# A change to a kernel

A Trainium2 kernel in raw Bass. Each change is traced through the code before it is run; then its result is given, and at the end why.

## The kernel

This version passes the check below.

~~~python
import concourse.bass as bass
from concourse import mybir
from contextlib import ExitStack
def product_network_kernel(
    nc: bass.Bass,
    r_inputs: bass.AP,
    tables: bass.AP,
    lin_w: bass.AP,
    lin_b: bass.AP,
    inner_w: bass.AP,
    w1: bass.AP,
    b1: bass.AP,
    w2: bass.AP,
    b2: bass.AP,
    out: bass.AP,
):
    fp32 = mybir.dt.float32
    fp32r = mybir.dt.float32r
    i32 = mybir.dt.int32
    u32 = mybir.dt.uint32
    ALU = mybir.AluOpType
    ACT = mybir.ActivationFunctionType
    AX_X = mybir.AxisListType.X
    B, F = r_inputs.shape
    _, V, E = tables.shape
    O = inner_w.shape[0]
    HID = w1.shape[1]
    P = 128
    TILES = B // P
    Q = 4
    EG = E // Q
    R = F * Q
    PARTS = 4
    K = PARTS * F
    OH = O // P
    BANK = 512
    GRP = BANK // P
    GRPS = EG // GRP
    STEP_COLS = 2 * BANK
    STEP_E = 2 * GRP
    CHUNKS = 4
    CH_STEPS = E // 2 // STEP_E
    STEPS = CHUNKS * CH_STEPS
    CH_COLS = CH_STEPS * STEP_COLS
    GATHER = 16 * F
    REGROUP = 16 * 2 * PARTS
    table_rows = tables.rearrange("f v e -> (f v) e")
    idx_dram = r_inputs.rearrange("(p t) f -> p (t f)", p=P)
    out_dram = out.rearrange("(p t) o -> p (t o)", p=P)
    lin_dram = lin_w.rearrange("(r g) o -> r g o", g=EG)
    ctx = ExitStack()
    with ctx:
        def sb(name, shape, dt=fp32):
            return ctx.enter_context(nc.sbuf_tensor(name, shape, dt))
        def sem(name):
            return ctx.enter_context(nc.semaphore(name))
        idx_raw = sb("idx_raw", [P, TILES * F], i32)
        idx_lim = sb("idx_lim", [P, TILES * F])
        idx_neg = sb("idx_neg", [P, TILES * F])
        idx_row = sb("idx_row", [P, TILES, F], u32)
        feat_row = sb("feat_row", [P, TILES * F], i32)
        idx_stage = sb("idx_stage", [P, 2, F], u32)
        emb = [sb(f"emb{s}", [P, F, E]) for s in range(2)]
        emb_hi = [sb(f"emb_hi{s}", [R, EG, P], fp32r) for s in range(2)]
        emb_lo = [sb(f"emb_lo{s}", [R, EG, P], fp32r) for s in range(2)]
        emb_parts = [sb(f"emb_parts{s}", [K, E, P], fp32r) for s in range(2)]
        squares = sb("squares", [P, CHUNKS, CH_COLS])
        part_sum = sb("part_sum", [P, CHUNKS, P])
        sq_sum = sb("sq_sum", [P, OH, P])
        lp = sb("lp", [P, 2, OH, P])
        hid = sb("hid", [HID + 1, 2, P])
        y_all = sb("y_all", [P, TILES])
        y_sig = sb("y_sig", [P, TILES])
        ident = sb("ident", [P, P])
        inner_sb = sb("inner_sb", [P, OH, F])
        inner_parts = sb("inner_parts", [P, OH, PARTS, F])
        innerT = sb("innerT", [K, OH, P], fp32r)
        lin_sb = squares[0:R, 0, :].rearrange("r (g o) -> r g o", o=O)
        linT = sb("linT", [P, 2, 2, OH, R])
        fold_hi = sb("fold_hi", [R, EG, HID], fp32r)
        fold_lo = sb("fold_lo", [R, EG, HID], fp32r)
        w1_sb = sb("w1_sb", [P, 2 * OH, HID])
        lin_b_sb = sb("lin_b_sb", [P, OH])
        b1_sb = sb("b1_sb", [HID, 1])
        hid_bias = sb("hid_bias", [HID, 1])
        w2_sb = sb("w2_sb", [HID + 1, 1])
        delta = [ctx.enter_context(nc.psum_tensor(f"delta{i}", [P, STEP_COLS], fp32)) for i in range(2)]
        turned = [ctx.enter_context(nc.psum_tensor(f"turned{i}", [P, BANK], fp32)) for i in range(2)]
        head = [ctx.enter_context(nc.psum_tensor(f"head{i}", [P, BANK], fp32)) for i in range(2)]
        pre_h = [head[s][0:HID, 0:P] for s in range(2)]
        y_ps = [head[s][:, P:P + 1] for s in range(2)]
        bias_ps = head[0][0:HID, 0:1]
        idx_loaded = sem("idx_loaded")
        inner_loaded = sem("inner_loaded")
        lin_loaded = sem("lin_loaded")
        small_loaded = sem("small_loaded")
        feat_ready = sem("feat_ready")
        ident_ready = sem("ident_ready")
        ident_zero = sem("ident_zero")
        idx_limited = sem("idx_limited")
        idx_based = sem("idx_based")
        rows_ready = sem("rows_ready")
        inner_high = sem("inner_high")
        inner_split = sem("inner_split")
        inner_turned = sem("inner_turned")
        innerT_ready = sem("innerT_ready")
        lin_turned = sem("lin_turned")
        linT_ready = sem("linT_ready")
        fold_done = sem("fold_done")
        fold_high = sem("fold_high")
        fold_ready = sem("fold_ready")
        bias_done = sem("bias_done")
        bias_ready = sem("bias_ready")
        ones_ready = sem("ones_ready")
        staged = sem("staged")
        gather_begun = sem("gather_begun")
        gathered = [sem(f"gathered{s}") for s in range(2)]
        tile_turned = sem("tile_turned")
        high_ready = sem("high_ready")
        low_ready = sem("low_ready")
        regrouped = [[sem(f"regrouped{s}_{m}") for m in range(2)] for s in range(2)]
        delta_done = sem("delta_done")
        squared = sem("squared")
        chunk_summed = sem("chunk_summed")
        half_summed = sem("half_summed")
        lp_ready = sem("lp_ready")
        linear_done = sem("linear_done")
        pre_h_done = sem("pre_h_done")
        hid_ready = sem("hid_ready")
        y_done = sem("y_done")
        y_kept = sem("y_kept")
        sig_ready = sem("sig_ready")
        out_stored = sem("out_stored")
        def count(j, s, each, more):
            return j * (2 * each) + (s * each + more)
        block = ctx.enter_context(nc.Block())
        @block.sync
        def _(sp):
            sp.dma_start(idx_raw[:, :], idx_dram).then_inc(idx_loaded, 16)
            sp.dma_start(inner_sb[:, :, :], inner_w.rearrange("(p h) f -> p h f", h=OH)).then_inc(inner_loaded, 16)
            sp.dma_start(w1_sb[:, :, :].rearrange("p (c h) n -> p c h n", h=OH),
                         w1.rearrange("(c p h) n -> p c h n", p=P, h=OH)).then_inc(small_loaded, 16)
            sp.dma_start(lin_b_sb[:, :], lin_b.rearrange("(p h) -> p h", h=OH)).then_inc(small_loaded, 16)
            sp.dma_start(b1_sb[:, :], b1.rearrange("(p o) -> p o", o=1)).then_inc(small_loaded, 16)
            sp.dma_start(w2_sb[0:HID, :], w2).then_inc(small_loaded, 16)
            sp.dma_start(w2_sb[HID:HID + 1, :], b2.rearrange("(p o) -> p o", o=1)).then_inc(small_loaded, 16)
            sp.dma_start(lin_sb[:, :, :], lin_dram).then_inc(lin_loaded, 16)
            def regroup_tile(j, s, first_use):
                sp.wait_ge(low_ready, count(j, s, GRPS, GRPS))
                if not first_use:
                    sp.wait_ge(delta_done, count(j, s, STEPS, -STEPS))
                for q in range(Q):
                    for part in range(PARTS):
                        src = (emb_hi, emb_lo)[part % 2][s]
                        sp.dma_start(emb_parts[s][part * F:(part + 1) * F, q * EG:(q + 1) * EG, :].bitcast(fp32),
                                     src[q::Q, :, :].bitcast(fp32)).then_inc(regrouped[s][q // 2], 16)
            regroup_tile(0, 0, True)
            regroup_tile(0, 1, True)
            with sp.Fori(1, TILES // 2) as j:
                regroup_tile(j, 0, False)
                regroup_tile(j, 1, False)
            sp.wait_ge(sig_ready, 1)
            sp.dma_start(out_dram, y_sig[:, :]).then_inc(out_stored, 16)
            sp.wait_ge(out_stored, 16)
        @block.gpsimd
        def _(pool):
            nc.gpsimd.iota(feat_row[:, :].rearrange("p (t f) -> p t f", f=F), [[0, TILES], [V, F]],
                           base=0, channel_multiplier=0).then_inc(feat_ready, 1)
            nc.gpsimd.memset(ident[:, :], 0.0).then_inc(ident_zero, 1)
            pool.wait_ge(ident_zero, 1)
            nc.gpsimd.affine_select(out=ident[:, :], in_=ident[:, :], compare_op=ALU.not_equal, fill=1.0,
                                    base=0, pattern=[[-1, P]], channel_multiplier=1).then_inc(ident_ready, 1)
            def gather_tile(j, s, first_use):
                pool.wait_ge(staged, count(j, s, 1, 1))
                if not first_use:
                    pool.wait_ge(tile_turned, count(j, s, GRPS, -GRPS))
                pool.sem_inc(gather_begun, 1)
                for f in range(F):
                    nc.gpsimd.indirect_dma_start(
                        emb[s][:, f, :], None, table_rows,
                        bass.IndirectOffsetOnAxis(ap=idx_stage[:, s, f:f + 1], axis=0)).then_inc(gathered[s], 16)
            gather_tile(0, 0, True)
            gather_tile(0, 1, True)
            with pool.Fori(1, TILES // 2) as j:
                gather_tile(j, 0, False)
                gather_tile(j, 1, False)
        @block.tensor
        def _(pe):
            pe.wait_ge(ident_ready, 1)
            pe.wait_ge(inner_split, 1)
            for h in range(OH):
                last = nc.tensor.transpose(turned[0][0:K, h * P:(h + 1) * P],
                                           inner_parts[:, h, :, :].rearrange("p c f -> p (c f)"), ident[:, :])
            last.then_inc(inner_turned, 1)
            pe.wait_ge(small_loaded, 16 * 5)
            for h in range(OH):
                last = nc.tensor.matmul(bias_ps, w1_sb[:, h, :], lin_b_sb[:, h:h + 1],
                                        start=(h == 0), stop=(h == OH - 1))
            last.then_inc(bias_done, 1)
            pe.wait_ge(lin_loaded, 16)
            def fold_products(i):
                pe.wait_ge(linT_ready, i + 1)
                for g in range(2):
                    for h in range(OH):
                        nc_last = nc.tensor.matmul(head[1][0:R, (2 * i + g) * HID:(2 * i + g + 1) * HID],
                                                   linT[:, i % 2, g, h, :], w1_sb[:, h, :],
                                                   start=(h == 0), stop=(h == OH - 1))
                nc_last.then_inc(fold_done, 1)
            for i in range(EG // 2):
                if i >= 2:
                    pe.wait_ge(linT_ready, i - 1)
                for g in range(2):
                    for h in range(OH):
                        c = (g * OH + h) * P
                        last = nc.tensor.transpose(delta[i % 2][:, c:c + R],
                                                   lin_sb[:, 2 * i + g, h::OH], ident[0:R, 0:R])
                last.then_inc(lin_turned, 1)
                if i >= 1:
                    fold_products(i - 1)
            fold_products(EG // 2 - 1)
            pe.wait_ge(fold_ready, 1)
            pe.wait_ge(bias_ready, 1)
            pe.wait_ge(innerT_ready, 1)
            def turn_tile(j, s):
                pe.wait_ge(gathered[s], (j + 1) * GATHER)
                for k in range(GRPS):
                    if k >= 2:
                        pe.wait_ge(low_ready, count(j, s, GRPS, k - 1))
                    for g in range(GRP):
                        last = nc.tensor.transpose(
                            turned[k % 2][0:R, g * P:(g + 1) * P],
                            emb[s][:, :, :].rearrange("p f e -> p (f e)")[:, k * GRP + g::EG], ident[:, :])
                    last.then_inc(tile_turned, 1)
            def delta_step(j, s, step):
                chunk, e0 = step // CH_STEPS, step % CH_STEPS * STEP_E
                m, h = chunk // OH, chunk % OH
                if step % (OH * CH_STEPS) == 0:
                    pe.wait_ge(regrouped[s][m], (j + 1) * REGROUP)
                if step >= 2:
                    pe.wait_ge(squared, count(j, s, STEPS, step - 1))
                for i in range(2):
                    e = m * E // 2 + e0 + i * GRP
                    last = nc.tensor.matmul(delta[step % 2][:, i * BANK:(i + 1) * BANK], innerT[:, h, :],
                                            emb_parts[s][:, e:e + GRP, :].rearrange("k e b -> k (e b)"),
                                            start=True, stop=True)
                last.then_inc(delta_done, 1)
            def linear_part(s, g):
                for part, (w, x) in enumerate(((fold_lo, emb_lo), (fold_lo, emb_hi), (fold_hi, emb_lo),
                                               (fold_hi, emb_hi))):
                    last = nc.tensor.matmul(pre_h[s], w[:, g, :], x[s][:, g, :],
                                            start=(g == 0 and part == 0), stop=False)
                return last
            def finish_lp(j, s):
                pe.wait_ge(lp_ready, count(j, s, OH, OH))
                for h in range(OH):
                    last = nc.tensor.matmul(pre_h[s], w1_sb[:, OH + h, :], lp[:, s, h, :],
                                            start=False, stop=(h == OH - 1))
                last.then_inc(pre_h_done, 1)
            def finish_y(j, s):
                pe.wait_ge(hid_ready, count(j, s, 1, 1))
                nc.tensor.matmul(y_ps[s], hid[:, s, :], w2_sb[:, :], start=True, stop=True).then_inc(y_done, 1)
            def tile(j, s, before):
                turn_tile(j, s)
                for step in range(STEPS):
                    delta_step(j, s, step)
                    last = linear_part(s, step)
                    if step == STEPS - 1:
                        last.then_inc(linear_done, 1)
                    if before is not None and step == 4:
                        finish_lp(*before)
                    if before is not None and step == 8:
                        finish_y(*before)
            tile(0, 0, None)
            tile(0, 1, (0, 0))
            with pe.Fori(1, TILES // 2) as j:
                tile(j, 0, (j - 1, 1))
                tile(j, 1, (j, 0))
            finish_lp(TILES // 2 - 1, 1)
            finish_y(TILES // 2 - 1, 1)
        @block.scalar
        def _(act):
            act.wait_ge(inner_turned, 1)
            nc.scalar.copy(innerT[:, :, :].rearrange("k h o -> k (h o)"),
                           turned[0][0:K, 0:OH * P]).then_inc(innerT_ready, 1)
            for i in range(EG // 2):
                act.wait_ge(lin_turned, i + 1)
                if i >= 2:
                    act.wait_ge(fold_done, i - 1)
                nc.scalar.copy(linT[:, i % 2, :, :, :].rearrange("p g h c -> p (g h) c"),
                               delta[i % 2][:, 0:2 * OH * P].rearrange("p (n c) -> p n c", c=P)[:, :, 0:R]).then_inc(linT_ready, 1)
            def keep_turned(j, s, k):
                act.wait_ge(tile_turned, count(j, s, GRPS, k + 1))
                nc.scalar.copy(emb_hi[s][:, k * GRP:(k + 1) * GRP, :].rearrange("r g b -> r (g b)"),
                               turned[k % 2][0:R, :]).then_inc(high_ready, 1)
            def square_step(j, s, step, first_tile):
                chunk = step // CH_STEPS
                act.wait_ge(delta_done, count(j, s, STEPS, step + 1))
                if not first_tile and step % CH_STEPS == 0:
                    act.wait_ge(chunk_summed, count(j, s, CHUNKS, chunk + 1 - CHUNKS))
                c = step % CH_STEPS * STEP_COLS
                nc.scalar.activation(squares[:, chunk, c:c + STEP_COLS], delta[step % 2][:, :],
                                     ACT.Square).then_inc(squared, 1)
            def root(j, s, h):
                act.wait_ge(half_summed, count(j, s, OH, h + 1))
                nc.scalar.activation(lp[:, s, h, :], sq_sum[:, h, :], ACT.Sqrt).then_inc(lp_ready, 1)
            def tile(j, s, before, first_use):
                if not first_use:
                    act.wait_ge(linear_done, count(j, s, 1, -1))
                for k in range(GRPS):
                    keep_turned(j, s, k)
                if before is not None:
                    root(*before, OH - 1)
                for step in range(STEPS):
                    square_step(j, s, step, before is None)
                    if step == STEPS - 2:
                        if not first_use:
                            act.wait_ge(pre_h_done, count(j, s, 1, -1))
                        root(j, s, 0)
            tile(0, 0, None, True)
            tile(0, 1, (0, 0), True)
            with act.Fori(1, TILES // 2) as j:
                tile(j, 0, (j - 1, 1), False)
                tile(j, 1, (j, 0), False)
            root(TILES // 2 - 1, 1, OH - 1)
            act.wait_ge(y_kept, TILES)
            nc.scalar.activation(y_sig[:, :], y_all[:, :], ACT.Sigmoid).then_inc(sig_ready, 1)
        @block.vector
        def _(dve):
            dve.wait_ge(idx_loaded, 16)
            nc.vector.tensor_scalar(idx_lim[:, :], idx_raw[:, :], -V, V - 1, ALU.max, ALU.min).then_inc(idx_limited, 1)
            dve.wait_ge(idx_limited, 1)
            nc.vector.tensor_scalar(idx_neg[:, :], idx_lim[:, :], 0, V, ALU.is_lt, ALU.mult).then_inc(idx_based, 1)
            dve.wait_ge(idx_based, 1)
            nc.vector.tensor_tensor(idx_lim[:, :], idx_lim[:, :], idx_neg[:, :], ALU.add).then_inc(idx_based, 1)
            dve.wait_ge(idx_based, 2)
            dve.wait_ge(feat_ready, 1)
            nc.vector.tensor_tensor(idx_row[:, :, :].rearrange("p t f -> p (t f)"), idx_lim[:, :],
                                    feat_row[:, :], ALU.add).then_inc(rows_ready, 1)
            dve.wait_ge(rows_ready, 1)
            for s in range(2):
                nc.vector.tensor_copy(idx_stage[:, s, :], idx_row[:, s, :]).then_inc(staged, 1)
            nc.vector.memset(hid[HID:HID + 1, :, :], 1.0).then_inc(ones_ready, 1)
            dve.wait_ge(inner_loaded, 16)
            for part in range(2):
                last = nc.vector.tensor_copy(inner_parts[:, :, part, :].bitcast(fp32r), inner_sb[:, :, :])
            last.then_inc(inner_high, 1)
            dve.wait_ge(inner_high, 1)
            for part in range(2, PARTS):
                last = nc.vector.tensor_tensor(inner_parts[:, :, part, :], inner_sb[:, :, :], inner_parts[:, :, 0, :],
                                               ALU.subtract)
            last.then_inc(inner_split, 1)
            dve.wait_ge(bias_done, 1)
            nc.vector.tensor_tensor(hid_bias[:, :], bias_ps, b1_sb[:, :], ALU.add).then_inc(bias_ready, 1)
            dve.wait_ge(fold_done, EG // 2)
            nc.vector.tensor_copy(fold_hi[:, :, :].rearrange("r g n -> r (g n)"),
                                  head[1][0:R, 0:EG * HID]).then_inc(fold_high, 1)
            dve.wait_ge(fold_high, 1)
            nc.vector.tensor_tensor(fold_lo[:, :, :].rearrange("r g n -> r (g n)"), head[1][0:R, 0:EG * HID],
                                    fold_hi[:, :, :].bitcast(fp32).rearrange("r g n -> r (g n)"),
                                    ALU.subtract).then_inc(fold_ready, 1)
            dve.wait_ge(bias_ready, 1)
            def sum_chunk(j, s, chunk, first_tile):
                dve.wait_ge(squared, count(j, s, STEPS, CH_STEPS * (chunk + 1)))
                nc.vector.tensor_reduce(part_sum[:, chunk, :], squares[:, chunk, :].rearrange("p (e b) -> p b e", b=P),
                                        AX_X, ALU.add).then_inc(chunk_summed, 1)
                if chunk >= OH:
                    h = chunk - OH
                    dve.wait_ge(chunk_summed, count(j, s, CHUNKS, chunk + 1))
                    if not first_tile:
                        dve.wait_ge(lp_ready, count(j, s, OH, h + 1 - OH))
                    nc.vector.tensor_tensor(sq_sum[:, h, :], part_sum[:, h, :], part_sum[:, chunk, :],
                                            ALU.add).then_inc(half_summed, 1)
            def relu(j, s):
                dve.wait_ge(pre_h_done, count(j, s, 1, 1))
                nc.vector.tensor_scalar(hid[0:HID, s, :], pre_h[s], hid_bias[:, :], 0.0,
                                        ALU.add, ALU.max).then_inc(hid_ready, 1)
            def keep_y(j, s):
                dve.wait_ge(y_done, count(j, s, 1, 1))
                nc.vector.tensor_copy(y_all[:, bass.ds(count(j, s, 1, 0), 1)], y_ps[s]).then_inc(y_kept, 1)
            def split_turned(j, s, k):
                dve.wait_ge(high_ready, count(j, s, GRPS, k + 1))
                cols = slice(k * GRP, (k + 1) * GRP)
                nc.vector.tensor_tensor(emb_lo[s][:, cols, :].rearrange("r g b -> r (g b)"), turned[k % 2][0:R, :],
                                        emb_hi[s][:, cols, :].bitcast(fp32).rearrange("r g b -> r (g b)"),
                                        ALU.subtract).then_inc(low_ready, 1)
            def tile(j, s, before, stage_next):
                for k in range(GRPS):
                    split_turned(j, s, k)
                if stage_next:
                    dve.wait_ge(gathered[s], (j + 1) * GATHER)
                    nc.vector.tensor_copy(idx_stage[:, s, :],
                                          idx_row[:, bass.ds(count(j, s, 1, 2), 1), :].rearrange("p t f -> p (t f)")
                                          ).then_inc(staged, 1)
                for chunk in range(CHUNKS):
                    sum_chunk(j, s, chunk, before is None)
                    if chunk == 1 and before is not None:
                        relu(*before)
                    if chunk == 2 and before is not None:
                        keep_y(*before)
            tile(0, 0, None, True)
            tile(0, 1, (0, 0), True)
            with dve.Fori(1, TILES // 2 - 1) as j:
                tile(j, 0, (j - 1, 1), True)
                tile(j, 1, (j, 0), True)
            last_pair = TILES // 2 - 1
            tile(last_pair, 0, (last_pair - 1, 1), False)
            tile(last_pair, 1, (last_pair, 0), False)
            relu(last_pair, 1)
            keep_y(last_pair, 1)
_INS = ['r_inputs', 'L0_rec_tables', 'L0_rec_lin_w', 'L0_rec_lin_b', 'L0_rec_inner_w',
        'L0_rec_w1', 'L0_rec_b1', 'L0_rec_w2', 'L0_rec_b2']
_OUTS = [((2048, 1), 'float32')]
def kernel(**inputs):
    import numpy as _np
    import concourse.bacc as _bacc
    from concourse import mybir as _mybir
    from concourse.bass_utils import run_bass_kernel_spmd as _run
    nc = _bacc.Bacc("TRN2", target_bir_lowering=False, num_devices=1)
    arrays, args = {}, []
    for name in _INS:
        a = _np.ascontiguousarray(inputs[name])
        arrays[f"in_{name}_dram"] = a
        args.append(nc.dram_tensor(f"in_{name}_dram", a.shape, _mybir.dt.from_np(a.dtype), kind="ExternalInput").ap())
    for i, (shape, dtype) in enumerate(_OUTS):
        dt = _mybir.dt.from_np(_np.dtype(dtype))
        args.append(nc.dram_tensor(f"out_{i}_dram", shape, dt, kind="ExternalOutput").ap())
    product_network_kernel(nc, *args)
    r = _run(nc, [arrays], core_ids=[0])
    return r.results[0]["out_0_dram"]
~~~

## The check

Each version is built for the chip and then run in the instruction-level simulator with its race detector on. The run must end, and the outputs must be finite and agree with the reference within bounds. A version can fail by a data race, a semaphore race, a deadlock, NaN or inf, wrong values, a read of memory that it has not written, or a refusal by the build. The simulator fills memory that was never written with NaN and refuses most reads of bytes that still belong to an earlier tile.

## Change 1, to the kernel above

~~~diff
--- before.py
+++ after.py
@@ -42,8 +42,13 @@
     CH_STEPS = E // 2 // STEP_E
     STEPS = CHUNKS * CH_STEPS
     CH_COLS = CH_STEPS * STEP_COLS
+    LAST = TILES // 2 - 1
     GATHER = 16 * F
-    REGROUP = 16 * 2 * PARTS
+    REGROUP = 16 * PARTS
+    TURN_AT = 8
+    ROOT_AT = 4
+    LP_AT = 6
+    Y_AT = 10
     table_rows = tables.rearrange("f v e -> (f v) e")
     idx_dram = r_inputs.rearrange("(p t) f -> p (t f)", p=P)
     out_dram = out.rearrange("(p t) o -> p (t o)", p=P)
@@ -118,7 +123,7 @@
         tile_turned = sem("tile_turned")
         high_ready = sem("high_ready")
         low_ready = sem("low_ready")
-        regrouped = [[sem(f"regrouped{s}_{m}") for m in range(2)] for s in range(2)]
+        regrouped = [[sem(f"regrouped{s}_{q}") for q in range(Q)] for s in range(2)]
         delta_done = sem("delta_done")
         squared = sem("squared")
         chunk_summed = sem("chunk_summed")
@@ -153,7 +158,7 @@
                     for part in range(PARTS):
                         src = (emb_hi, emb_lo)[part % 2][s]
                         sp.dma_start(emb_parts[s][part * F:(part + 1) * F, q * EG:(q + 1) * EG, :].bitcast(fp32),
-                                     src[q::Q, :, :].bitcast(fp32)).then_inc(regrouped[s][q // 2], 16)
+                                     src[q::Q, :, :].bitcast(fp32)).then_inc(regrouped[s][q], 16)
             regroup_tile(0, 0, True)
             regroup_tile(0, 1, True)
             with sp.Fori(1, TILES // 2) as j:
@@ -231,12 +236,13 @@
                             turned[k % 2][0:R, g * P:(g + 1) * P],
                             emb[s][:, :, :].rearrange("p f e -> p (f e)")[:, k * GRP + g::EG], ident[:, :])
                     last.then_inc(tile_turned, 1)
-            def delta_step(j, s, step):
+            def delta_step(j, s, step, first_tile):
                 chunk, e0 = step // CH_STEPS, step % CH_STEPS * STEP_E
                 m, h = chunk // OH, chunk % OH
-                if step % (OH * CH_STEPS) == 0:
-                    pe.wait_ge(regrouped[s][m], (j + 1) * REGROUP)
-                if step >= 2:
+                q, first_e = divmod(m * E // 2 + e0, EG)
+                if h == 0 and first_e == 0:
+                    pe.wait_ge(regrouped[s][q], (j + 1) * REGROUP)
+                if step >= 2 or not first_tile:
                     pe.wait_ge(squared, count(j, s, STEPS, step - 1))
                 for i in range(2):
                     e = m * E // 2 + e0 + i * GRP
@@ -251,7 +257,7 @@
                                             start=(g == 0 and part == 0), stop=False)
                 return last
             def finish_lp(j, s):
-                pe.wait_ge(lp_ready, count(j, s, OH, OH))
+                pe.wait_ge(lp_ready, count(j, s, 1, 1))
                 for h in range(OH):
                     last = nc.tensor.matmul(pre_h[s], w1_sb[:, OH + h, :], lp[:, s, h, :],
                                             start=False, stop=(h == OH - 1))
@@ -259,24 +265,29 @@
             def finish_y(j, s):
                 pe.wait_ge(hid_ready, count(j, s, 1, 1))
                 nc.tensor.matmul(y_ps[s], hid[:, s, :], w2_sb[:, :], start=True, stop=True).then_inc(y_done, 1)
-            def tile(j, s, before):
-                turn_tile(j, s)
+            def tile(j, s, before, after, first_use=False):
                 for step in range(STEPS):
-                    delta_step(j, s, step)
+                    if before is not None and step == LP_AT:
+                        finish_lp(*before)
+                    if before is not None and step == Y_AT:
+                        finish_y(*before)
+                    if after is not None and step == TURN_AT:
+                        turn_tile(*after)
+                    delta_step(j, s, step, before is None)
+                    if step == 0 and not first_use:
+                        pe.wait_ge(y_kept, count(j, s, 1, -1))
                     last = linear_part(s, step)
-                    if step == STEPS - 1:
-                        last.then_inc(linear_done, 1)
-                    if before is not None and step == 4:
-                        finish_lp(*before)
-                    if before is not None and step == 8:
-                        finish_y(*before)
-            tile(0, 0, None)
-            tile(0, 1, (0, 0))
-            with pe.Fori(1, TILES // 2) as j:
-                tile(j, 0, (j - 1, 1))
-                tile(j, 1, (j, 0))
-            finish_lp(TILES // 2 - 1, 1)
-            finish_y(TILES // 2 - 1, 1)
+                last.then_inc(linear_done, 1)
+            turn_tile(0, 0)
+            tile(0, 0, None, (0, 1), first_use=True)
+            tile(0, 1, (0, 0), (1, 0), first_use=True)
+            with pe.Fori(1, LAST) as j:
+                tile(j, 0, (j - 1, 1), (j, 1))
+                tile(j, 1, (j, 0), (j + 1, 0))
+            tile(LAST, 0, (LAST - 1, 1), (LAST, 1))
+            tile(LAST, 1, (LAST, 0), None)
+            finish_lp(LAST, 1)
+            finish_y(LAST, 1)
         @block.scalar
         def _(act):
             act.wait_ge(inner_turned, 1)
@@ -288,10 +299,13 @@
                     act.wait_ge(fold_done, i - 1)
                 nc.scalar.copy(linT[:, i % 2, :, :, :].rearrange("p g h c -> p (g h) c"),
                                delta[i % 2][:, 0:2 * OH * P].rearrange("p (n c) -> p n c", c=P)[:, :, 0:R]).then_inc(linT_ready, 1)
-            def keep_turned(j, s, k):
-                act.wait_ge(tile_turned, count(j, s, GRPS, k + 1))
-                nc.scalar.copy(emb_hi[s][:, k * GRP:(k + 1) * GRP, :].rearrange("r g b -> r (g b)"),
-                               turned[k % 2][0:R, :]).then_inc(high_ready, 1)
+            def keep_turned(j, s, first_use):
+                if not first_use:
+                    act.wait_ge(linear_done, count(j, s, 1, -1))
+                for k in range(GRPS):
+                    act.wait_ge(tile_turned, count(j, s, GRPS, k + 1))
+                    nc.scalar.copy(emb_hi[s][:, k * GRP:(k + 1) * GRP, :].rearrange("r g b -> r (g b)"),
+                                   turned[k % 2][0:R, :]).then_inc(high_ready, 1)
             def square_step(j, s, step, first_tile):
                 chunk = step // CH_STEPS
                 act.wait_ge(delta_done, count(j, s, STEPS, step + 1))
@@ -300,28 +314,30 @@
                 c = step % CH_STEPS * STEP_COLS
                 nc.scalar.activation(squares[:, chunk, c:c + STEP_COLS], delta[step % 2][:, :],
                                      ACT.Square).then_inc(squared, 1)
-            def root(j, s, h):
-                act.wait_ge(half_summed, count(j, s, OH, h + 1))
-                nc.scalar.activation(lp[:, s, h, :], sq_sum[:, h, :], ACT.Sqrt).then_inc(lp_ready, 1)
-            def tile(j, s, before, first_use):
+            def root(j, s, first_use):
+                act.wait_ge(half_summed, count(j, s, OH, OH))
                 if not first_use:
-                    act.wait_ge(linear_done, count(j, s, 1, -1))
-                for k in range(GRPS):
-                    keep_turned(j, s, k)
-                if before is not None:
-                    root(*before, OH - 1)
+                    act.wait_ge(pre_h_done, count(j, s, 1, -1))
+                nc.scalar.activation(lp[:, s, :, :].rearrange("p h b -> p (h b)"),
+                                     sq_sum[:, :, :].rearrange("p h b -> p (h b)"), ACT.Sqrt).then_inc(lp_ready, 1)
+            def tile(j, s, before, after):
                 for step in range(STEPS):
+                    if before is not None and step == ROOT_AT:
+                        root(*before)
+                    if after is not None and step == TURN_AT:
+                        keep_turned(*after)
                     square_step(j, s, step, before is None)
-                    if step == STEPS - 2:
-                        if not first_use:
-                            act.wait_ge(pre_h_done, count(j, s, 1, -1))
-                        root(j, s, 0)
-            tile(0, 0, None, True)
-            tile(0, 1, (0, 0), True)
-            with act.Fori(1, TILES // 2) as j:
-                tile(j, 0, (j - 1, 1), False)
-                tile(j, 1, (j, 0), False)
-            root(TILES // 2 - 1, 1, OH - 1)
+            keep_turned(0, 0, True)
+            tile(0, 0, None, (0, 1, True))
+            tile(0, 1, (0, 0, True), (1, 0, False))
+            tile(1, 0, (0, 1, True), (1, 1, False))
+            tile(1, 1, (1, 0, False), (2, 0, False))
+            with act.Fori(2, LAST) as j:
+                tile(j, 0, (j - 1, 1, False), (j, 1, False))
+                tile(j, 1, (j, 0, False), (j + 1, 0, False))
+            tile(LAST, 0, (LAST - 1, 1, False), (LAST, 1, False))
+            tile(LAST, 1, (LAST, 0, False), None)
+            root(LAST, 1, False)
             act.wait_ge(y_kept, TILES)
             nc.scalar.activation(y_sig[:, :], y_all[:, :], ACT.Sigmoid).then_inc(sig_ready, 1)
         @block.vector
@@ -367,7 +383,7 @@
                     h = chunk - OH
                     dve.wait_ge(chunk_summed, count(j, s, CHUNKS, chunk + 1))
                     if not first_tile:
-                        dve.wait_ge(lp_ready, count(j, s, OH, h + 1 - OH))
+                        dve.wait_ge(lp_ready, count(j, s, 1, 0))
                     nc.vector.tensor_tensor(sq_sum[:, h, :], part_sum[:, h, :], part_sum[:, chunk, :],
                                             ALU.add).then_inc(half_summed, 1)
             def relu(j, s):
@@ -377,36 +393,40 @@
             def keep_y(j, s):
                 dve.wait_ge(y_done, count(j, s, 1, 1))
                 nc.vector.tensor_copy(y_all[:, bass.ds(count(j, s, 1, 0), 1)], y_ps[s]).then_inc(y_kept, 1)
-            def split_turned(j, s, k):
-                dve.wait_ge(high_ready, count(j, s, GRPS, k + 1))
-                cols = slice(k * GRP, (k + 1) * GRP)
-                nc.vector.tensor_tensor(emb_lo[s][:, cols, :].rearrange("r g b -> r (g b)"), turned[k % 2][0:R, :],
-                                        emb_hi[s][:, cols, :].bitcast(fp32).rearrange("r g b -> r (g b)"),
-                                        ALU.subtract).then_inc(low_ready, 1)
-            def tile(j, s, before, stage_next):
+            def split_turned(j, s, stage_next):
                 for k in range(GRPS):
-                    split_turned(j, s, k)
+                    dve.wait_ge(high_ready, count(j, s, GRPS, k + 1))
+                    cols = slice(k * GRP, (k + 1) * GRP)
+                    nc.vector.tensor_tensor(emb_lo[s][:, cols, :].rearrange("r g b -> r (g b)"),
+                                            turned[k % 2][0:R, :],
+                                            emb_hi[s][:, cols, :].bitcast(fp32).rearrange("r g b -> r (g b)"),
+                                            ALU.subtract).then_inc(low_ready, 1)
                 if stage_next:
                     dve.wait_ge(gathered[s], (j + 1) * GATHER)
                     nc.vector.tensor_copy(idx_stage[:, s, :],
                                           idx_row[:, bass.ds(count(j, s, 1, 2), 1), :].rearrange("p t f -> p (t f)")
                                           ).then_inc(staged, 1)
+            def tile(j, s, before, after):
                 for chunk in range(CHUNKS):
+                    if after is not None and chunk * CH_STEPS == TURN_AT:
+                        split_turned(*after)
+                    if before is not None and chunk == 1:
+                        relu(*before)
+                    if before is not None and chunk == 3:
+                        keep_y(*before)
                     sum_chunk(j, s, chunk, before is None)
-                    if chunk == 1 and before is not None:
-                        relu(*before)
-                    if chunk == 2 and before is not None:
-                        keep_y(*before)
-            tile(0, 0, None, True)
-            tile(0, 1, (0, 0), True)
-            with dve.Fori(1, TILES // 2 - 1) as j:
-                tile(j, 0, (j - 1, 1), True)
-                tile(j, 1, (j, 0), True)
-            last_pair = TILES // 2 - 1
-            tile(last_pair, 0, (last_pair - 1, 1), False)
-            tile(last_pair, 1, (last_pair, 0), False)
-            relu(last_pair, 1)
-            keep_y(last_pair, 1)
+            split_turned(0, 0, True)
+            tile(0, 0, None, (0, 1, True))
+            tile(0, 1, (0, 0), (1, 0, True))
+            with dve.Fori(1, LAST - 1) as j:
+                tile(j, 0, (j - 1, 1), (j, 1, True))
+                tile(j, 1, (j, 0), (j + 1, 0, True))
+            tile(LAST - 1, 0, (LAST - 2, 1), (LAST - 1, 1, True))
+            tile(LAST - 1, 1, (LAST - 1, 0), (LAST, 0, False))
+            tile(LAST, 0, (LAST - 1, 1), (LAST, 1, False))
+            tile(LAST, 1, (LAST, 0), None)
+            relu(LAST, 1)
+            keep_y(LAST, 1)
 _INS = ['r_inputs', 'L0_rec_tables', 'L0_rec_lin_w', 'L0_rec_lin_b', 'L0_rec_inner_w',
         'L0_rec_w1', 'L0_rec_b1', 'L0_rec_w2', 'L0_rec_b2']
 _OUTS = [((2048, 1), 'float32')]
~~~

### Trace

1. The diff, in order.
   - Constants: LAST, REGROUP halved, and the positions TURN_AT 8, ROOT_AT 4, LP_AT 6, Y_AT 10.
   - `regrouped` becomes one semaphore per slot and q, and the SP increments follow.
   - PE `delta_step`: waits per q; the `squared` wait now also covers steps 0 and 1 after the first tile.
   - `finish_lp`: waits for one `lp_ready` per tile.
   - PE `tile`: turns the next tile at step 8, with a new `y_kept` wait; first and last pairs are peeled.
   - ACT: `keep_turned` for the next tile at step 8; one `root` over both halves of `sq_sum` at step 4 of the next tile.
   - DVE: `lp_ready` count changed; `split_turned` before chunk 2; `relu` before chunk 1, `keep_y` before chunk 3; loops peeled.

2. Sizes. Output rows 2048 give TILES=16 and LAST=7. E and F are not printed as numbers. `linear_part(s, step)` needs STEPS=EG, which CHUNKS=4 gives. The two m halves with `chunk // OH` give OH=2. If CH_STEPS were not a divisor of 8, DVE would never reach TURN_AT; E=64 fits the constants (CH_STEPS 4, STEPS 16, EG 16, GRPS 4), and is used below. SBUF allocations are unchanged and four semaphores are added.

3. Regroup counts. Four DMAs per q per tile add 64, and REGROUP is 64. For h=0, m=0: e0 = 0, 8, 16, 24, so the waits fall at step 0 (q0) and step 2 (q1). For m=1: step 8 (q2) and step 10 (q3). Steps 4-7 reuse q0 and q1; steps 12-15 reuse q2 and q3. Can the slot's next tile meet this wait early? SP holds it on `delta_done` for the whole earlier tile, so each sum comes only from its own four DMAs. The full count means landed data.

4. Let t=2j+s. Does `linear_part` at step 0 see all of emb_hi/emb_lo[s]? The q0 wait precedes it, and SP issued those DMAs only after `low_ready` ≥ 4(t+1). Each low increment follows its high one. Covered.

5. Delta banks. At tile t, step n, PE waits `squared` ≥ 16t+n-1, meaning the square two steps back is complete. Tile 1 step 0 needs 15, so step 14 of tile 0, the last user of delta[0]. Tile 0 steps 0 and 1 follow the fold, whose `linT_ready` waits PE has passed. Holds.

6. Turned banks, u=t+1. At k=0,1 there is no `low_ready` wait. Could DVE still be reading tile t's k=2,3? PE passed the q0 wait of tile t, which depends on `low_ready` ≥ 4t+4. k=2,3 wait for 4u+1 and 4u+2. For u=0, `innerT_ready` covers the old content of turned[0]. ACT then DVE reads of one bank are ordered by `high_ready`.

7. Emb buffers. ACT waits `linear_done` ≥ u-1 before overwriting emb_hi[s'], so tile u-2 has finished its products. The regroup DMAs that read the slot finished too, since PE waited for all four q counts before that last product. Tile 2: needs 1, tile 0. Tile 1 is marked True and needs nothing. DVE's emb_lo write inherits this from `high_ready`. The gather for u+2 waits `tile_turned` ≥ 4(u+1), protecting emb[s'].

8. Head banks. Tile t accumulates in head[s]; `finish_lp` and `finish_y` of t-1 use head[1-s]. The Trainium skill's PSUM page says a starting matmul clears written bits over the whole bank and quadrants it writes. Does the y matmul (start=True) clear an open group? It comes after `finish_lp` and `hid_ready` for that same tile, when pre_h there is finished and read. The next pre_h in that bank starts at tile t+1 step 0, after `y_kept` ≥ t, hence after `keep_y(t-1)`. This replaces the order formerly obtained elsewhere. For tiles 0 and 1, `bias_ready` and `fold_ready` close the earlier uses.

9. lp and sq_sum. `root(t-1)` waits `half_summed` ≥ 2t, both halves, and increments once; `finish_lp` wants t. Its overwrite of lp waits `pre_h_done` ≥ t-2, so tile t-3, the slot's last reader, is done. For root of tile 2 that is 1, and tiles 0 and 1 are marked True. DVE writes sq_sum of tile t at chunk 2 after `lp_ready` ≥ t, so root(t-1) has read. Merging h and b is contiguous, 256 elements, legal for ACT.

10. part_sum. Chunk 0 of tile t can now run before root(t-1). Is the old h=0 add finished reading? It was issued before reduce 3, and DVE waited for reduce 3's `chunk_summed` after it; the Trainium skill gives VectorE a strict FIFO queue. part_sum[1] is rewritten only after `relu`, whose `pre_h_done` follows root(t-1) and thus both adds.

11. Deadlock, middle tile t.
    - PE runs steps 0-5, needing squares 0-3; ACT makes these with `chunk_summed` ≥ 4t-3, already present from tile t-1.
    - ACT stops at root(t-1), which needs DVE's chunk 3 of t-1; of the squares, that needs only old ones.
    - PE's `finish_lp` proceeds; DVE, after chunk 0, runs `relu`, then chunk 1, which needs squares 4-7. PE steps 6 and 7 do not wait on it.
    - At step 8 PE turns u, ACT keeps after square 7, DVE splits after chunk 1; k=2 waits for split 0, which has its inputs.
    - DVE chunk 2 needs squares 8-11. PE passes step 10 because `relu` ran at chunk 1. `keep_y` precedes chunk 3 and needs only step 10.
    - PE tile t+1 step 0 needs `y_kept` ≥ t, already reachable.
    No cycle.

12. Could `gathered` for u block turning? Stage u comes from `split_turned(u-2)`, during tile u-3; pool also needs tile u-2 turned. Both precede step 8 of tile u-1. `split_turned(0, 0, True)` stages row 2 after gather 0, when idx_stage is free.

13. Loop ends. PE Fori runs j=1..6, turning tiles up to 14; peeled (7,0) turns 15. ACT j=2..6, the same. DVE j=1..5 splits through tile 12, then 13 True, 14 and 15 False; staged rows are 2..15. After (12, staging) the row index is (5+1)*2+2=14, in range. Tail: `finish_lp(7,1)` needs `lp_ready` 16, given by `root(LAST, 1, False)` once `half_summed` is 32; relu, y and `y_kept` 16 follow.

14. hid[s] is rewritten by relu(t) after DVE's `keep_y(t-2)` waited for `y_done`. squares rewrites keep `chunk_summed`. Both remain ordered.

15. Forecast: a pass. The riskiest new access is the early turn and overwrite of the turned and emb_hi buffers in the middle of another tile. The q0 `regrouped` wait closes the first, and `act.wait_ge(linear_done, count(j, s, 1, -1))` closes the second. Residual doubt is the unprinted E and the depth of the peeled counts.

Verdict before the run: it passes the check (chance of passing: 90 in 100).

### Result

The version passed the check.

## Why change 1 passed

A near version failed with a data race:

~~~text
PsumBankConflict: PSUM bank conflict (core 0): DVE READ(head0) and the earlier PE WRITE(head0) both use PSUM bank 6, partitions 0-31, and nothing orders them: the earlier instruction is PE instruction #323 and engine DVE is only synchronized with PE instructions through #283.
Prior Instruction I-907 :  PE Matmult out=[dt.float32@head0_set:[[512, 32], [1, 128]]] in=[dt.float32r@emb_hi0_set+128:[[2048, 104], [1, 128]], dt.float32r@fold_hi_set+32:[[512, 104], [1, 32]]] start_tensor_calc=False stop_tensor_calc=False tile_size=(128, 32) tile_position=(0, 0) 
[cut]
~~~

From that version to this one:

~~~diff
--- before.py
+++ after.py
@@ -266,5 +266,5 @@
                 pe.wait_ge(hid_ready, count(j, s, 1, 1))
                 nc.tensor.matmul(y_ps[s], hid[:, s, :], w2_sb[:, :], start=True, stop=True).then_inc(y_done, 1)
-            def tile(j, s, before, after):
+            def tile(j, s, before, after, first_use=False):
                 for step in range(STEPS):
                     if before is not None and step == LP_AT:
@@ -275,9 +275,11 @@
                         turn_tile(*after)
                     delta_step(j, s, step, before is None)
+                    if step == 0 and not first_use:
+                        pe.wait_ge(y_kept, count(j, s, 1, -1))
                     last = linear_part(s, step)
                 last.then_inc(linear_done, 1)
             turn_tile(0, 0)
-            tile(0, 0, None, (0, 1))
-            tile(0, 1, (0, 0), (1, 0))
+            tile(0, 0, None, (0, 1), first_use=True)
+            tile(0, 1, (0, 0), (1, 0), first_use=True)
             with pe.Fori(1, LAST) as j:
                 tile(j, 0, (j - 1, 1), (j, 1))
~~~

It holds because of `pe.wait_ge(y_kept, count(j, s, 1, -1))`. `y_ps[s]` and `pre_h[s]` share the bank of `head[s]`. Before `linear_part` first writes that bank in tile n, the wait asks for n-1 copies, so `keep_y` of tile n-2 has finished. Tile 2 waits for 1.

The near version lacked this wait. Its message sets a DVE read of head0 against a PE matmul at `emb_hi0_set+128` and `fold_hi_set+32`. Those offsets are group g=1 of slot 0, part `(fold_hi, emb_hi)`. The reader is not named. It is likely `keep_y`, because `relu`'s read is followed by `hid_ready`, on which `finish_y` waits.

The kernel before change 1 had no such line. There DVE ran `keep_y` after chunk 2, then split the next tile, and PE's `regrouped` wait implied `low_ready` of that tile. The change moves the split ahead of chunk 2 and so ahead of `keep_y`, so `low_ready` no longer implies the copy.

The deciding rule is that two engines must be ordered on one PSUM bank and quadrant, even at different columns. It comes from the Trainium skill's PSUM page, and the message applies it to bank 6.

On a chip. No chip run of this version is shown, and a pass in the simulator leaves that open.

The trace in hindsight. The forecast was right. Step 8 decided it: its "after `y_kept` ≥ t, hence after `keep_y(t-1)`" is the very order that the near version lacked. It left the old protection as "formerly obtained elsewhere", and step 15 named the turned and emb_hi buffers as riskiest rather than the head bank. Step 2 rested on a guess, E=64. The message settles it: the row step 2048 of emb_hi0 over P=128 gives EG=16, so E=64, and 104 partitions give F=26. The clean run settles the doubt over the peeled counts, for the simulator only.

To carry over. When software pipelining moves a PSUM read past the step whose semaphore used to imply it, check each later write to the same bank, at other columns too, for a wait that still covers that read.
